# A change to a kernel

A Trainium2 kernel in Tile for eight cores. Each change is traced through the code before it is run; then its result is given, and at the end why.

## The inputs

From the reference program:

~~~python
kernel_name = 'mk_xattn_ffn_d2_seqx_r8_50ddb7'
~~~

The reference program's inputs, by name, type and shape, before any split over the cores:

~~~text
x: bfloat16 [16, 256, 128]
ctx_512: bfloat16 [16, 64, 64]
L0_xattn_Wk: bfloat16 [128, 128]
L0_xattn_bk: bfloat16 [128]
L0_xattn_Wq: bfloat16 [128, 128]
L0_xattn_bq: bfloat16 [128]
L0_xattn_Wv: bfloat16 [128, 128]
L0_xattn_bv: bfloat16 [128]
L0_xattn_Wck: bfloat16 [64, 128]
L0_xattn_bck: bfloat16 [128]
L0_xattn_Wcq: bfloat16 [128, 128]
L0_xattn_bcq: bfloat16 [128]
L0_xattn_Wcv: bfloat16 [64, 128]
L0_xattn_bcv: bfloat16 [128]
L0_xattn_Wp: bfloat16 [128, 128]
L0_xattn_bp: bfloat16 [128]
L0_ffn_Wr: bfloat16 [128, 8]
L0_ffn_br: bfloat16 [8]
L0_ffn_W1: bfloat16 [8, 128, 128]
L0_ffn_b1: bfloat16 [8, 128]
L0_ffn_W2: bfloat16 [8, 128, 128]
L0_ffn_b2: bfloat16 [8, 128]
L1_xattn_Wq: bfloat16 [128, 128]
L1_xattn_bq: bfloat16 [128]
L1_xattn_Wk: bfloat16 [64, 128]
L1_xattn_bk: bfloat16 [128]
L1_xattn_Wv: bfloat16 [64, 128]
L1_xattn_bv: bfloat16 [128]
L1_ffn_wr: bfloat16 [8, 128]
L1_ffn_w1: bfloat16 [8, 128, 512]
L1_ffn_b1: bfloat16 [8, 512]
L1_ffn_w2: bfloat16 [8, 512, 128]
L1_ffn_b2: bfloat16 [8, 128]
~~~

## The kernel

This version passes the check below.

~~~python
import concourse.bass as bass
import concourse.tile as tile
from concourse import mybir
BF = mybir.dt.bfloat16
F32 = mybir.dt.float32
I32 = mybir.dt.int32
U32 = mybir.dt.uint32
ACT = mybir.ActivationFunctionType
ALU = mybir.AluOpType
AX = mybir.AxisListType
ENG = mybir.EngineType
SHARD = ("core_a", "core_b", "hbm")
GROUPS = [list(range(8))]
CAP = 1280.0
SC = float(1.0 / 8.0 ** 0.5)
def input_shard_spec():
    return {"x": (SHARD, None, None), "ctx_512": (SHARD, None, None)}
def kernel(tc, ins, outs):
    nc = tc.nc
    x, ctx = ins["x"], ins["ctx_512"]
    out = outs[0]
    pid = nc.partition_id()
    with (
        tc.tile_pool(name="const", bufs=1) as cp,
        tc.tile_pool(name="work", bufs=2) as wp,
        tc.tile_pool(name="prob", bufs=5) as pp,
        tc.tile_pool(name="hid", bufs=8) as hp_,
        tc.tile_pool(name="big", bufs=2, space=bass.MemoryType.PSUM) as pbig,
        tc.tile_pool(name="acc", bufs=1, space=bass.MemoryType.PSUM) as pacc,
        tc.tile_pool(name="misc", bufs=2, space=bass.MemoryType.PSUM) as pm,
        tc.manual_schedule(engines={ENG.Activation, ENG.Pool, ENG.SP, ENG.PE, ENG.DVE}),
    ):
        x_sb = cp.tile([128, 2, 2, 128], BF, name="x_sb")
        xv = x[:, :, :].rearrange("b (p t) d -> p b t d", t=2)
        def load(name, shape, src, eng):
            t = cp.tile(shape, BF, name=name)
            eng.dma_start(out=t[:], in_=src)
            return t
        def col(key, eng):
            return load("c_" + key, [128, 1], ins[key][:].unsqueeze(1), eng)
        def w0(key, eng, k=128):
            return load("w_" + key, [k, 128], ins["L0_xattn_" + key][:, :], eng)
        SP, AC, GP = nc.sync, nc.scalar, nc.gpsimd
        LNEXP = "natural_log_exp_and_others"
        nc.scalar.preload_act_table_set(LNEXP)
        SP.dma_start(out=x_sb[:], in_=xv)
        w = {}
        w["Wk"] = w0("Wk", AC)
        w["Wq"] = w0("Wq", SP)
        iot = cp.tile([128, 1], I32, name="iot")
        GP.iota(iot[:], pattern=[[0, 1]], base=0, channel_multiplier=1)
        bk = col("L0_xattn_bk", GP)
        ident = cp.tile([128, 128], BF, name="ident")
        GP.memset(ident[:], 0.0)
        GP.affine_select(out=ident[:], in_=ident[:], pattern=[[-1, 128]], compare_op=ALU.not_equal, fill=1.0, base=0, channel_multiplier=1)
        bq = col("L0_xattn_bq", GP)
        w["Wv"] = w0("Wv", SP)
        bvb = load("bvb", [128, 128], ins["L0_xattn_bv"][:].unsqueeze(0).to_broadcast([128, 128]), SP)
        ctx_sb = load("ctx_sb", [128, 64], ctx[:, :, :].rearrange("b k c -> (b k) c"), SP)
        w["Wck"] = w0("Wck", SP, 64)
        w["Wcq"] = w0("Wcq", SP)
        w["Wcv"] = w0("Wcv", SP, 64)
        bck = col("L0_xattn_bck", GP)
        bcq = col("L0_xattn_bcq", GP)
        bcvb = load("bcvb", [128, 128], ins["L0_xattn_bcv"][:].unsqueeze(0).to_broadcast([128, 128]), SP)
        w["Wp"] = w0("Wp", SP)
        bpb = load("bpb", [128, 128], ins["L0_xattn_bp"][:].unsqueeze(0).to_broadcast([128, 128]), SP)
        w1k = load("w1k", [64, 128], ins["L1_xattn_Wk"][:, :], SP)
        w1v = load("w1v", [64, 128], ins["L1_xattn_Wv"][:, :], SP)
        w1q = load("w1q", [128, 128], ins["L1_xattn_Wq"][:, :], SP)
        fWr = load("fWr", [128, 8], ins["L0_ffn_Wr"][:, :], SP)
        br_row = load("br_row", [1, 8], ins["L0_ffn_br"][:].unsqueeze(0), SP)
        fW1 = load("fW1", [128, 8, 128], ins["L0_ffn_W1"][:, :, :].rearrange("e d f -> d e f"), SP)
        fW2 = load("fW2", [128, 8, 128], ins["L0_ffn_W2"][:, :, :].rearrange("e f d -> f e d"), SP)
        wz = cp.tile([128, 512], BF, name="wz")
        nc.vector.memset(wz[:], 0.0)
        eps = cp.tile([128, 1], F32, name="eps")
        nc.vector.memset(eps[:], 1e-5)
        one1 = cp.tile([1, 1], F32, name="one1")
        nc.vector.memset(one1[:], 1.0)
        jm = cp.tile([128, 4], BF, name="jm")
        iof = cp.tile([128, 1], F32, name="iof")
        nc.vector.tensor_scalar(out=iot[:], in0=iot[:], scalar1=31, scalar2=None, op0=ALU.bitwise_and)
        nc.vector.tensor_scalar(out=iot[:], in0=iot[:], scalar1=3, scalar2=None, op0=ALU.arith_shift_right)
        nc.vector.tensor_copy(out=iof[:], in_=iot[:])
        for j in range(4):
            nc.vector.tensor_scalar(out=jm[:, j : j + 1], in0=iof[:], scalar1=float(j), scalar2=None, op0=ALU.is_equal)
        VS = []
        for b in range(2):
            t_ = cp.tile([128, 2, 16, 9], BF, name="VS%d" % b)
            nc.vector.memset(t_[:, :, :, 8:9], 1.0)
            VS.append(t_)
        VC = cp.tile([128, 2, 4, 2, 2, 9], BF, name="VC")
        GP.memset(VC[:], 0.0)
        for u in range(2):
            GP.memset(VC[64 * u : 64 * u + 64, :, :, :, u, 8:9], 1.0)
        h4s = []
        for b in range(2):
            t_ = cp.tile([128, 2, 128], BF, name="h4_%d" % b)
            nc.vector.memset(t_[:, :, 0:1], 1.0)
            h4s.append(t_)
        ones = cp.tile([128, 256], BF, name="ones")
        nc.vector.memset(ones[:], 1.0)
        def warm_in(dst, n):
            for _ in range(n):
                nc.tensor.matmul(dst, lhsT=wz[:, 0:128], rhs=wz[:, 0 : dst.shape[-1]], start=False, stop=True, skip_group_check=True)
        def evac(b, dst, src):
            if b == 0:
                nc.scalar.copy(dst, src)
            else:
                nc.vector.tensor_copy(out=dst, in_=src)
        def stats(src):
            st = wp.tile([128, 2, 6], F32, name="st")
            mv = wp.tile([128, 2, 2], F32, name="mv")
            for t in range(2):
                nc.vector.bn_stats(out=st[:, t, :], in_=src[:, t, :])
            for t in range(2):
                nc.vector.bn_aggr(out=mv[:, t, :], in_=st[:, t, :])
            return mv
        def rstd_(mv):
            lnv = wp.tile([128, 2], F32, name="lnv")
            rs = wp.tile([128, 2], F32, name="rstd")
            nc.scalar.activation(lnv[:], mv[:, :, 1], ACT.Ln, bias=eps[:])
            nc.scalar.activation(rs[:], lnv[:], ACT.Exp, scale=-0.5)
            return rs
        def normal(h, src, mv, rs, lo=0):
            for t in range(2):
                nc.vector.tensor_scalar(out=h[:, t, lo:], in0=src[:, t, lo:], scalar1=mv[:, t, 0:1], scalar2=rs[:, t : t + 1], op0=ALU.subtract, op1=ALU.mult)
        def transposes(h):
            tp = pm.tile([128, 2, 128], BF, name="m")
            for t in range(2):
                nc.tensor.transpose(tp[:, t, :], h[:, t, :], ident[:])
            return tp
        ctxT = cp.tile([64, 128], BF, name="ctxT")
        ctxD = cp.tile([64, 2, 2, 64], BF, name="ctxD")
        kcTm = cp.tile([128, 4, 128], BF, name="kcTm")
        def ctx_1():
            tp = pm.tile([128, 1024], BF, name="m")
            nc.tensor.transpose(tp[0:64, 0:128], ctx_sb[:], ident[:])
            nc.vector.tensor_copy(out=ctxT[:], in_=tp[0:64, 0:128])
            nc.vector.tensor_copy(out=ctxD[:], in_=ctxT[:].rearrange("c (b k) -> c b k", b=2).unsqueeze(2).to_broadcast([64, 2, 2, 64]))
        def ctx_2():
            mp = pm.tile([128, 512], F32, name="m")
            nc.tensor.matmul(mp[:, 0:128], lhsT=w["Wck"][:], rhs=ctxT[:], start=True, stop=True)
            kc = wp.tile([128, 128], BF, name="kc")
            nc.vector.tensor_scalar(out=kc[:], in0=mp[:, 0:128], scalar1=bck[:], scalar2=None, op0=ALU.add)
            for j in range(4):
                nc.vector.tensor_scalar(out=kcTm[:, j, :], in0=kc[:], scalar1=jm[:, j : j + 1], scalar2=None, op0=ALU.mult)
        def ctx_3():
            mp = pm.tile([128, 512], F32, name="m")
            for b in range(2):
                nc.tensor.matmul(mp[:, b * 128 : b * 128 + 128], lhsT=ctxD[:, b, :, :].rearrange("c u k -> c (u k)"), rhs=w["Wcv"][:], start=True, stop=True)
            for b in range(2):
                for u in range(2):
                    rr = slice(64 * u, 64 * u + 64)
                    nc.vector.tensor_tensor(
                        out=VC[rr, b, :, :, u, 0:8],
                        in0=mp[rr, b * 128 : b * 128 + 128].rearrange("p (g u j d) -> p g u j d", g=4, u=2, j=2)[:, :, u],
                        in1=bcvb[rr].rearrange("p (g u j d) -> p g u j d", g=4, u=2, j=2)[:, :, u],
                        op=ALU.add,
                    )
        def front_ln(b):
            xb = x_sb[:, b]
            mv = stats(xb)
            rs = rstd_(mv)
            h = wp.tile([128, 2, 128], BF, name="ha_")
            normal(h, xb, mv, rs)
            return h
        def front_t(b, h):
            tp = transposes(h)
            hT = wp.tile([128, 256], BF, name="hTa")
            nc.vector.tensor_copy(out=hT[:].rearrange("d (p t) -> d t p", t=2), in_=tp[:])
            return hT
        def front_kq(b, hT):
            mk = pm.tile([128, 512], F32, name="m")
            nc.tensor.matmul(mk[:, 0:256], lhsT=w["Wk"][:], rhs=hT[:], start=True, stop=True)
            mq = pm.tile([128, 512], F32, name="m")
            nc.tensor.matmul(mq[:, 0:256], lhsT=w["Wq"][:], rhs=hT[:], start=True, stop=True)
            kTm = wp.tile([128, 4, 256], BF, name="kTm")
            qT = wp.tile([128, 256], BF, name="qT")
            kT = wp.tile([128, 256], BF, name="kT")
            nc.vector.tensor_scalar(out=kT[:], in0=mk[:, 0:256], scalar1=bk[:], scalar2=None, op0=ALU.add)
            if b == 0:
                nc.scalar.activation(qT[:], mq[:, 0:256], ACT.Identity, bias=bq[:])
            else:
                nc.vector.tensor_scalar(out=qT[:], in0=mq[:, 0:256], scalar1=bq[:], scalar2=None, op0=ALU.add)
            for j in range(4):
                nc.vector.tensor_scalar(out=kTm[:, j, :], in0=kT[:], scalar1=jm[:, j : j + 1], scalar2=None, op0=ALU.mult)
            return kTm, qT
        def front_v(b, hT):
            mv_ = pm.tile([128, 512], F32, name="m")
            for t in range(2):
                nc.tensor.matmul(mv_[:, t * 128 : t * 128 + 128], lhsT=hT[:, t * 128 : t * 128 + 128], rhs=w["Wv"][:], start=True, stop=True)
            nc.vector.tensor_tensor(
                out=VS[b][:, :, :, 0:8],
                in0=mv_[:, 0:256].rearrange("p (t h d) -> p t h d", t=2, h=16),
                in1=bvb[:].rearrange("p (h d) -> p h d", h=16).unsqueeze(1).to_broadcast([128, 2, 16, 8]),
                op=ALU.add,
            )
        def front_qc(b, hT):
            mq = pm.tile([128, 512], F32, name="m")
            nc.tensor.matmul(mq[:, 0:256], lhsT=w["Wcq"][:], rhs=hT[:], start=True, stop=True)
            qcT = wp.tile([128, 256], BF, name="qcT")
            nc.vector.tensor_scalar(out=qcT[:], in0=mq[:, 0:256], scalar1=bcq[:], scalar2=None, op0=ALU.add)
            return qcT
        def rg(g):
            return slice(32 * g, 32 * g + 32)
        def scores(b, kind, gp, kTm, qT, qcT):
            s = pbig.tile([128, 2, 512], F32, name="s")
            p = pp.tile([128, 2, 512], BF, name="p")
            if kind[0] == "A":
                for ji in range(2):
                    for gi in range(2):
                        r = rg(2 * gp + gi)
                        nc.tensor.matmul(s[:, gi, ji * 256 : ji * 256 + 256], lhsT=kTm[r, 2 * kind[1] + ji, 0:128], rhs=qT[r, :], start=True, stop=True)
            elif kind[0] == "B":
                for j in range(4):
                    for gi in range(2):
                        r = rg(2 * gp + gi)
                        nc.tensor.matmul(s[:, gi, j * 128 : j * 128 + 128], lhsT=kTm[r, j, 128:256], rhs=qT[r, 128:256], start=True, stop=True)
            else:
                for ji in range(2):
                    for hf in range(2):
                        for gi in range(2):
                            r = rg(2 * gp + gi)
                            nc.tensor.matmul(s[64 * hf : 64 * hf + 64, gi, ji * 256 : ji * 256 + 256], lhsT=kcTm[r, 2 * hf + ji, b * 64 : b * 64 + 64], rhs=qcT[r, :], start=True, stop=True)
            nc.scalar.activation(p[:], s[:], ACT.Exp, scale=SC)
            if kind[0] == "A":
                m = p[:].rearrange("p g (j q) -> p g j q", q=256)[:, :, :, 0:128]
                nc.gpsimd.affine_select(out=m, in_=m, pattern=[[0, 2], [0, 2], [1, 128]], compare_op=ALU.is_ge, fill=0.0, base=0, channel_multiplier=-1)
            elif kind[0] == "B":
                m = p[:].rearrange("p g (j q) -> p g j q", q=128)
                nc.gpsimd.affine_select(out=m, in_=m, pattern=[[0, 2], [0, 4], [1, 128]], compare_op=ALU.is_ge, fill=0.0, base=0, channel_multiplier=-1)
            return p
        def pv(acc, b, kind, gp, p):
            aS = acc["S"][:, 0:288].rearrange("p (t h c) -> p t h c", t=2, c=9) if kind[0] != "C" else None
            aC = acc["C"][:, 0:288].rearrange("p (t g j c) -> p t g j c", t=2, g=4, j=2) if kind[0] == "C" else None
            for gi in range(2):
                g = 2 * gp + gi
                if kind[0] == "A":
                    for ji in range(2):
                        h = 4 * g + 2 * kind[1] + ji
                        for t in range(2):
                            nc.tensor.matmul(aS[:, t, h, :], lhsT=p[:, gi, ji * 256 + t * 128 : ji * 256 + t * 128 + 128], rhs=VS[b][:, 0, h, :], start=(kind[1] == 0 and gp == 0 and gi == 0 and ji == 0 and t == 0), stop=True, skip_group_check=True)
                elif kind[0] == "B":
                    for j in range(4):
                        h = 4 * g + j
                        nc.tensor.matmul(aS[:, 1, h, :], lhsT=p[:, gi, j * 128 : j * 128 + 128], rhs=VS[b][:, 1, h, :], start=False, stop=True, skip_group_check=True)
                else:
                    for ji in range(2):
                        for t in range(2):
                            nc.tensor.matmul(aC[:, t, g, ji, :], lhsT=p[:, gi, ji * 256 + t * 128 : ji * 256 + t * 128 + 128], rhs=VC[:, b, g, ji].rearrange("p u c -> p (u c)"), start=(gp == 0 and gi == 0 and ji == 0 and t == 0), stop=True, skip_group_check=True)
        def new_acc(which):
            return pacc.tile([128, 512], F32, name="acc" + which)
        ORDER = [[("A", 0), ("A", 1), ("C", 0), ("B", 0)], [("C", 0), ("A", 0), ("A", 1), ("B", 0)]]
        x4 = cp.tile([128, 2, 256], BF, name="x4")
        accm = cp.tile([128, 2, 2, 128], F32, name="accm")
        hT4 = cp.tile([128, 512], BF, name="hT4")
        def router0(b):
            aC = accs[b]["C"]
            R0 = wp.tile([1, 16], F32, name="R0")
            nc.vector.reciprocal(out=R0[:], in_=aC[0:1, 0:144].rearrange("p (n c) -> p n c", c=9)[:, :, 8])
            yc0 = wp.tile([1, 128], F32, name="yc0")
            for u in range(2):
                nc.vector.tensor_tensor(
                    out=yc0[:].rearrange("p (g u j d) -> p g u j d", g=4, u=2, j=2)[:, :, u],
                    in0=aC[0:1, 0:144].rearrange("p (g j u c) -> p g u j c", g=4, j=2, c=9)[:, :, u, :, 0:8],
                    in1=R0[:].rearrange("p (g j u) -> p g u j", j=2, u=2)[:, :, u].unsqueeze(3).to_broadcast([1, 4, 2, 8]),
                    op=ALU.mult,
                )
            y0 = wp.tile([1, 128], BF, name="y0")
            nc.vector.tensor_tensor(out=y0[:].rearrange("p (h d) -> p h d", d=8), in0=yc0[:].rearrange("p (h d) -> p h d", d=8), in1=VS[b][0:1, 0, :, 0:8], op=ALU.add)
            yield
            mr = pm.tile([128, 512], F32, name="m")
            nc.tensor.matmul(mr[:, 0:1], lhsT=y0[:], rhs=ones[0:1, 0:1], start=True, stop=True)
            y0T = wp.tile([128, 1], BF, name="y0T")
            nc.vector.tensor_copy(out=y0T[:], in_=mr[:, 0:1])
            yield
            mr = pm.tile([128, 512], F32, name="m")
            nc.tensor.matmul(mr[0:1, 0:128], lhsT=y0T[:], rhs=w["Wp"][:], start=True, stop=True)
            x10 = wp.tile([1, 128], F32, name="x10")
            nc.vector.tensor_add(out=x10[:], in0=mr[0:1, 0:128], in1=xr[0:1, b, 0, :])
            st0 = wp.tile([1, 6], F32, name="st0")
            mv0 = wp.tile([1, 2], F32, name="mv0")
            nc.vector.bn_stats(out=st0[:], in_=x10[:])
            nc.vector.bn_aggr(out=mv0[:], in_=st0[:])
            ln0 = wp.tile([1, 1], F32, name="ln0")
            rs0 = wp.tile([1, 1], F32, name="rs0")
            nc.scalar.activation(ln0[:], mv0[:, 1:2], ACT.Ln, bias=eps[0:1, :])
            nc.scalar.activation(rs0[:], ln0[:], ACT.Exp, scale=-0.5)
            xm0 = wp.tile([1, 128], F32, name="xm0")
            nc.vector.tensor_scalar(out=xm0[:], in0=x10[:], scalar1=mv0[:, 0:1], scalar2=None, op0=ALU.subtract)
            yield
            mr = pm.tile([128, 512], F32, name="m")
            nc.tensor.matmul(mr[:, 0:1], lhsT=xm0[:], rhs=one1[:], start=True, stop=True)
            xm0T = wp.tile([128, 1], F32, name="xm0T")
            nc.vector.tensor_copy(out=xm0T[:], in_=mr[:, 0:1])
            yield
            mr = pm.tile([128, 512], F32, name="m")
            nc.tensor.matmul(mr[0:1, 0:8], lhsT=xm0T[:], rhs=fWrf[:], start=True, stop=True)
            sc = wp.tile([1, 8], F32, name="sc")
            nc.vector.scalar_tensor_tensor(out=sc[:], in0=mr[0:1, 0:8], scalar=rs0[:], in1=brf[:], op0=ALU.mult, op1=ALU.add)
            m8 = wp.tile([1, 8], F32, name="m8")
            i8 = wp.tile([1, 8], U32, name="i8")
            nc.vector.max_with_indices(out_max=m8[:], out_indices=i8[:], in_=sc[:])
            chosen[b] = i8
            yield
        chosen, evs = {}, {}
        def load_choice(b):
            evs[b] = [nc.tensor.value_load(chosen[b][0:1, k : k + 1], min_val=0, max_val=7) for k in range(2)]
        def chain(b, acc):
            aS, aC = acc["S"], acc["C"]
            R = wp.tile([128, 2, 32], F32, name="R")
            yS = wp.tile([128, 2, 128], BF, name="yS")
            yC = wp.tile([128, 2, 128], BF, name="yC")
            nc.vector.reciprocal(out=R[:, 1, :], in_=aC[:, 0:288].rearrange("p (n c) -> p n c", c=9)[:, :, 8])
            for u in range(2):
                nc.vector.tensor_tensor(
                    out=yC[:].rearrange("p t (g u j d) -> p (t g) u j d", g=4, u=2, j=2)[:, :, u],
                    in0=aC[:, 0:288].rearrange("p (n j u c) -> p n u j c", j=2, u=2, c=9)[:, :, u, :, 0:8],
                    in1=R[:, 1, :].rearrange("p (n j u) -> p n u j", j=2, u=2)[:, :, u].unsqueeze(3).to_broadcast([128, 8, 2, 8]),
                    op=ALU.mult,
                )
            yield
            nc.vector.reciprocal(out=R[:, 0, :], in_=aS[:, 0:288].rearrange("p (n c) -> p n c", c=9)[:, :, 8])
            nc.vector.tensor_tensor(out=yS[:].rearrange("p t (h d) -> p (t h) d", d=8), in0=aS[:, 0:288].rearrange("p (n c) -> p n c", c=9)[:, :, 0:8], in1=R[:, 0, :].unsqueeze(2).to_broadcast([128, 32, 8]), op=ALU.mult)
            y = wp.tile([128, 2, 128], BF, name="y")
            nc.vector.tensor_tensor(out=y[:], in0=yS[:], in1=yC[:], op=ALU.add)
            yield
            tp = transposes(y)
            yT = wp.tile([128, 256], BF, name="yT")
            nc.vector.tensor_copy(out=yT[:], in_=tp[:].rearrange("d t p -> d (t p)"))
            yield
            mp = pm.tile([128, 2, 128], F32, name="m")
            for t in range(2):
                nc.tensor.matmul(mp[:, t, :], lhsT=yT[:, t::2], rhs=w["Wp"][:], start=True, stop=True)
            x1 = wp.tile([128, 2, 128], F32, name="x1")
            nc.vector.tensor_add(out=x1[:], in0=mp[:], in1=xr[:, b])
            yield
            mv = stats(x1)
            rs = rstd_(mv)
            h = wp.tile([128, 2, 128], BF, name="hf")
            normal(h, x1, mv, rs)
            yield
            tp = transposes(h)
            hT = wp.tile([128, 256], BF, name="hTf")
            nc.vector.tensor_copy(out=hT[:], in_=tp[:].rearrange("d t p -> d (t p)"))
            yield
            ev = evs[b]
            hp = pm.tile([128, 2, 256], F32, name="m")
            ga = wp.tile([128, 2, 256], BF, name="ga")
            fW1f = fW1[:].rearrange("p e f -> p (e f)")
            fW2f = fW2[:].rearrange("p e f -> p (e f)")
            for k in range(2):
                nc.tensor.matmul(hp[:, k, :], lhsT=fW1f[:, bass.ds(ev[k] * 128, 128)], rhs=hT[:], start=True, stop=False)
                nc.tensor.matmul(hp[:, k, :], lhsT=fb1z[:, bass.ds(ev[k] * 128, 128)], rhs=ones[:], start=False, stop=True)
            yield "gelu"
            nc.scalar.activation(ga[:], hp[:], ACT.Gelu)
            mp = pm.tile([128, 2, 128], F32, name="m")
            for t in range(2):
                for k in range(2):
                    nc.tensor.matmul(mp[:, t, :], lhsT=ones[:, 0:128], rhs=fb2z[:, bass.ds(ev[k] * 128, 128)], start=(t == 0 and k == 0), stop=False, skip_group_check=True)
            for t in range(2):
                for k in range(2):
                    nc.tensor.matmul(mp[:, t, :], lhsT=ga[:, k, t * 128 : t * 128 + 128], rhs=fW2f[:, bass.ds(ev[k] * 128, 128)], start=False, stop=True, skip_group_check=True)
            x2 = wp.tile([128, 2, 128], F32, name="x2")
            nc.vector.scalar_tensor_tensor(out=x2[:], in0=mp[:], scalar=0.5, in1=x1[:], op0=ALU.mult, op1=ALU.add)
            mv = stats(x2)
            yield "postgelu"
            if b == 0:
                nc.scalar.preload_act_table_set(LNEXP)
            rs = rstd_(mv)
            h = wp.tile([128, 2, 128], BF, name="hc")
            normal(h, x2, mv, rs)
            yield
            tp = transposes(h)
            hT = wp.tile([128, 256], BF, name="hTc")
            evac(b, hT[:], tp[:].rearrange("d t p -> d (t p)"))
            yield
            sp = pm.tile([128, 2, 64], F32, name="m")
            for t in range(2):
                nc.tensor.matmul(sp[:, t, :], lhsT=ones[:, 0:128], rhs=crow[:, b * 64 : b * 64 + 64], start=True, stop=False)
                nc.tensor.matmul(sp[:, t, :], lhsT=hT[:, t * 128 : t * 128 + 128], rhs=M1[:, b * 64 : b * 64 + 64], start=False, stop=True)
            nm = wp.tile([128, 2], F32, name="nm")
            nc.vector.tensor_reduce(out=nm[:], in_=sp[:], axis=AX.X, op=ALU.max, negate=True)
            p = wp.tile([128, 2, 64], BF, name="p1")
            L = wp.tile([128, 2], F32, name="L1")
            for t in range(2):
                nc.scalar.activation(p[:, t, :], sp[:, t, :], ACT.Exp, bias=nm[:, t : t + 1], accum_out=L[:, t : t + 1])
            yield
            R1 = wp.tile([128, 2], F32, name="R1")
            nc.vector.reciprocal(out=R1[:], in_=L[:])
            tp = pm.tile([128, 1024], BF, name="m")
            for t in range(2):
                nc.tensor.transpose(tp[0:64, t * 128 : t * 128 + 128], p[:, t, :], ident[:])
            pT = wp.tile([64, 256], BF, name="pT")
            evac(b, pT[:], tp[0:64, 0:256])
            yield
            mp = pm.tile([128, 512], F32, name="m")
            for t in range(2):
                nc.tensor.matmul(mp[:, t * 128 : t * 128 + 128], lhsT=pT[:, t * 128 : t * 128 + 128], rhs=v1[:, b, :], start=True, stop=True)
            x3 = accm[:, b]
            for t in range(2):
                nc.vector.scalar_tensor_tensor(out=x3[:, t, :], in0=mp[:, t * 128 : t * 128 + 128], scalar=R1[:, t : t + 1], in1=x2[:, t, :], op0=ALU.mult, op1=ALU.add)
            mv = stats(x3)
            yield
            rs = rstd_(mv)
            normal(h4s[b], x3, mv, rs, lo=1)
            yield
            tp = transposes(h4s[b])
            nc.vector.tensor_copy(out=hT4[:, b * 256 : b * 256 + 256], in_=tp[:].rearrange("d t p -> d (t p)"))
            yield "end"
        xr = cp.tile([128, 2, 2, 128], F32, name="xr")
        fWrf = cp.tile([128, 8], F32, name="fWrf")
        brf = cp.tile([1, 8], F32, name="brf")
        fb1z = cp.tile([128, 1024], BF, name="fb1z")
        fb2z = cp.tile([128, 1024], BF, name="fb2z")
        k1T = cp.tile([128, 128], BF, name="k1T")
        v1 = cp.tile([64, 2, 128], BF, name="v1")
        w1qT = cp.tile([128, 128], BF, name="w1qT")
        M1 = cp.tile([128, 128], BF, name="M1")
        crow = cp.tile([128, 128], BF, name="crow")
        nc.vector.memset(crow[:], 0.0)
        mw1 = cp.tile([128, 8, 512], BF, name="mw1")
        mw1b = cp.tile([128, 8, 512], BF, name="mw1b")
        mw2 = cp.tile([128, 8, 4, 128], BF, name="mw2")
        wr2 = cp.tile([128, 16], BF, name="wr2")
        tri = cp.tile([128, 128], BF, name="tri")
        io8 = cp.tile([128, 8], F32, name="io8")
        rmask = cp.tile([128, 8, 8], F32, name="rmask")
        GP.memset(fb1z[:], 0.0)
        GP.memset(fb2z[:], 0.0)
        SP.dma_start(out=fb1z[0:1, :], in_=ins["L0_ffn_b1"][:, :].rearrange("e f -> (e f)").unsqueeze(0))
        SP.dma_start(out=fb2z[0:1, :], in_=ins["L0_ffn_b2"][:, :].rearrange("e f -> (e f)").unsqueeze(0))
        b1q = col("L1_xattn_bq", SP)
        b1k = col("L1_xattn_bk", SP)
        bv1b = load("bv1b", [64, 128], ins["L1_xattn_bv"][:].unsqueeze(0).to_broadcast([64, 128]), SP)
        mwr = load("mwr", [8, 128], ins["L1_ffn_wr"][:, :], SP)
        mwrb = load("mwrb", [128, 8], ins["L1_ffn_wr"][:, 0:1].rearrange("e o -> o e").to_broadcast([128, 8]), SP)
        b2sb = load("b2sb", [8, 128], ins["L1_ffn_b2"][:, :], SP)
        for q in range(2):
            es = slice(4 * q, 4 * q + 4)
            SP.dma_start(out=mw1[:, es, :], in_=ins["L1_ffn_w1"][es, :, :].rearrange("e d f -> d e f"))
            SP.dma_start(out=mw1b[:, es, :], in_=ins["L1_ffn_w1"][es, 0:1, :].rearrange("e o f -> o e f").to_broadcast([128, 4, 512]))
        for q in range(2):
            es = slice(4 * q, 4 * q + 4)
            SP.dma_start(out=mw2[:, es, :, :], in_=ins["L1_ffn_w2"][es, :, :].rearrange("e (c f) d -> f e c d", f=128))
        def late_x():
            for b in range(2):
                GP.tensor_tensor(out=xr[:, b], in0=x_sb[:, b], in1=bpb[:].unsqueeze(1).to_broadcast([128, 2, 128]), op=ALU.add)
            nc.vector.tensor_copy(out=fWrf[:], in_=fWr[:])
            nc.vector.tensor_copy(out=brf[:], in_=br_row[:])
        def late_l1a():
            mp = pm.tile([128, 512], F32, name="m")
            nc.tensor.matmul(mp[:, 0:128], lhsT=w1k[:], rhs=ctxT[:], start=True, stop=True)
            nc.vector.tensor_scalar(out=k1T[:], in0=mp[:, 0:128], scalar1=b1k[:], scalar2=None, op0=ALU.add)
            tp = pm.tile([128, 1024], BF, name="m")
            nc.tensor.transpose(tp[:, 0:128], w1q[:], ident[:])
            nc.vector.tensor_copy(out=w1qT[:], in_=tp[:, 0:128])
        def late_l1b():
            mp = pm.tile([128, 512], F32, name="m")
            for b in range(2):
                nc.tensor.matmul(mp[0:64, b * 128 : b * 128 + 128], lhsT=ctxT[:, b * 64 : b * 64 + 64], rhs=w1v[:], start=True, stop=True)
            nc.vector.tensor_tensor(out=v1[:], in0=mp[0:64, 0:256].rearrange("p (b d) -> p b d", b=2), in1=bv1b[:].unsqueeze(1).to_broadcast([64, 2, 128]), op=ALU.add)
        def late_l1c():
            mp = pm.tile([128, 512], F32, name="m")
            nc.tensor.matmul(mp[:, 0:128], lhsT=w1qT[:], rhs=k1T[:], start=True, stop=True)
            nc.tensor.matmul(mp[0:1, 128:256], lhsT=b1q[:], rhs=k1T[:], start=True, stop=True)
            nc.vector.tensor_copy(out=M1[:], in_=mp[:, 0:128])
            nc.vector.tensor_copy(out=crow[0:1, :], in_=mp[0:1, 128:256])
        def late_router():
            tp = pm.tile([128, 1024], BF, name="m")
            nc.tensor.transpose(tp[:, 0:8], mwr[:, :], ident[0:8, 0:8])
            wrd = wp.tile([128, 8], F32, name="wrd")
            nc.vector.tensor_tensor(out=wrd[:], in0=tp[:, 0:8], in1=mwrb[:], op=ALU.subtract)
            nc.vector.tensor_copy(out=wr2[:, 0:8], in_=wrd[:])
            nc.vector.tensor_tensor(out=wr2[:, 8:16], in0=wrd[:], in1=wr2[:, 0:8], op=ALU.subtract)
        def late_w1(e):
            GP.tensor_tensor(out=mw1[:, e, :], in0=mw1[:, e, :], in1=mw1b[:, e, :], op=ALU.subtract)
        def late_pool():
            GP.memset(tri[:], 1.0)
            GP.affine_select(out=tri[:], in_=tri[:], pattern=[[1, 128]], compare_op=ALU.is_gt, fill=0.0, base=0, channel_multiplier=-1)
            GP.iota(io8[:], pattern=[[1, 8]], base=0, channel_multiplier=0, allow_small_or_imprecise_dtypes=True)
            GP.memset(rmask[:], 1.0)
            GP.affine_select(out=rmask[:], in_=rmask[:], pattern=[[1, 8], [-1, 8]], compare_op=ALU.is_gt, fill=0.0, base=0, channel_multiplier=0)
        fr = [{}, {}]
        def do_t(b):
            fr[b]["hT"] = front_t(b, fr[b]["h"])
        def do_kq(b):
            fr[b]["kTm"], fr[b]["qT"] = front_kq(b, fr[b]["hT"])
        def do_qc(b):
            fr[b]["qcT"] = front_qc(b, fr[b]["hT"])
        wt = pbig.tile([128, 2, 512], F32, name="s")
        for i in range(10):
            nc.tensor.matmul(wt[:, i % 2, :], lhsT=wz[:, 0:128], rhs=wz[:], start=True, stop=True, skip_group_check=True)
        fr[0]["h"] = front_ln(0)
        do_t(0)
        for i in range(2):
            nc.tensor.matmul(wt[:, i % 2, :], lhsT=wz[:, 0:128], rhs=wz[:], start=True, stop=True, skip_group_check=True)
        do_kq(0)
        fr[1]["h"] = front_ln(1)
        accs, gens = [None, None], [None, None]
        r0 = [None, None]
        def start_chain(b):
            gens[b] = chain(b, accs[b])
            next(gens[b])
        def start_r0(b):
            r0[b] = router0(b)
            next(r0[b])
        def step(b):
            return lambda: next(gens[b])
        def rstep(b):
            return lambda: next(r0[b])
        work = {
            0: [lambda: front_v(0, fr[0]["hT"]), ctx_1],
            1: [lambda: do_qc(0), ctx_2],
            2: [ctx_3, late_x],
            3: [lambda: do_t(1)],
            4: [lambda: do_qc(1)],
            5: [lambda: do_kq(1)],
            6: [lambda: front_v(1, fr[1]["hT"])],
            8: [lambda: start_r0(0), lambda: start_chain(0)],
            9: [rstep(0)],
            10: [step(0), rstep(0)],
            11: [step(0), rstep(0)],
            12: [lambda: start_r0(1), step(0), rstep(0)],
            13: [rstep(1), step(0)],
            14: [rstep(1), lambda: start_chain(1), step(0)],
            15: [rstep(1)],
            16: [rstep(1)],
        }
        LP = 2
        chunks = [(b, kind, gp) for b in range(2) for kind in ORDER[b] for gp in range(2)]
        ps = []
        n_ch = len(chunks)
        accs = [{}, {}]
        for i in range(n_ch + 1 + LP):
            if i < n_ch:
                b, kind, gp = chunks[i]
                ps.append(scores(b, kind, gp, fr[b]["kTm"], fr[b]["qT"], fr[b].get("qcT")))
            k = i - 1
            if k < 0:
                continue
            for f in work.get(k, []):
                f()
            j = k - LP
            if 0 <= j < n_ch:
                b, kind, gp = chunks[j]
                which = "C" if kind[0] == "C" else "S"
                if which not in accs[b]:
                    accs[b][which] = new_acc(which)
                pv(accs[b], b, kind, gp, ps[j])
        late_l1a()
        late_l1b()
        load_choice(0)
        load_choice(1)
        late_pool()
        next(gens[1])
        for e in range(8):
            late_w1(e)
        SP.dma_start(out=mw1[0:1, :, :], in_=ins["L1_ffn_b1"][:, :].unsqueeze(0))
        wt2 = pbig.tile([128, 2, 512], F32, name="s")
        nc.tensor.matmul(wt2[:, 0, :], lhsT=wz[:, 0:128], rhs=wz[:], start=True, stop=True, skip_group_check=True)
        r = None
        while r != "gelu":
            r = next(gens[0])
        r = None
        while r != "gelu":
            r = next(gens[1])
        next(gens[0])
        next(gens[1])
        late_l1c()
        late_router()
        while True:
            a_ = next(gens[0])
            b_ = next(gens[1])
            if b_ == "end":
                break
        NE = 8
        units = [(b, e) for b in range(2) for e in range(NE)]
        has = {}
        def w1_unit(u):
            b, e = units[u]
            s = pbig.tile([128, 4, 256], F32, name="s")
            ha = hp_.tile([128, 4, 256], BF, name="ha")
            for c in range(4):
                nc.tensor.matmul(s[:, c, :], lhsT=mw1[:, e, c * 128 : c * 128 + 128], rhs=hT4[:, b * 256 : b * 256 + 256], start=True, stop=True)
            nc.scalar.activation(ha[:], s[:], ACT.Gelu_apprx_tanh)
            has[u] = ha
        def w2_unit(u):
            b, e = units[u]
            ha = has.pop(u)
            yp = (pacc.tile([128, 2, 128], F32, name="accS" if u % 4 == 0 else "accC") if u % 2 == 0 else pm.tile([128, 2, 128], F32, name="m"))
            for t in range(2):
                for c in range(4):
                    nc.tensor.matmul(yp[:, t, :], lhsT=ha[:, c, t * 128 : t * 128 + 128], rhs=mw2[:, e, c, :], start=(c == 0), stop=(c == 3))
            for t in range(2):
                o = x4[:, b, t * 128 : t * 128 + 128] if e == NE - 1 else accm[:, b, t, :]
                nc.vector.scalar_tensor_tensor(out=o, in0=yp[:, t, :], scalar=gt[:, 2 * b + t, e : e + 1], in1=accm[:, b, t, :], op0=ALU.mult, op1=ALU.add)
        w1_unit(0)
        lg = pm.tile([128, 4, 16], F32, name="m")
        for t in range(4):
            nc.tensor.matmul(lg[:, t, :], lhsT=hT4[:, t * 128 : t * 128 + 128], rhs=wr2[:], start=True, stop=True)
        w1_unit(1)
        lgs = cp.tile([128, 4, 8], F32, name="lgs")
        lgh = cp.tile([128, 4, 8], F32, name="lgh")
        nc.vector.tensor_copy(out=lgh[:], in_=lg[:, :, 0:8])
        nc.vector.tensor_tensor(out=lgs[:], in0=lg[:, :, 8:16], in1=lgh[:], op=ALU.add)
        m8 = cp.tile([128, 4, 8], F32, name="m8r")
        i8 = cp.tile([128, 4, 8], U32, name="i8r")
        for t in range(4):
            nc.vector.max_with_indices(out_max=m8[:, t, :], out_indices=i8[:, t, :], in_=lgs[:, t, :])
        i8f = cp.tile([128, 4, 2], F32, name="i8f")
        nc.vector.tensor_copy(out=i8f[:], in_=i8[:, :, 0:2])
        oh = [cp.tile([128, 4, 8], F32, name="oh%d" % k) for k in range(2)]
        for k in range(2):
            nc.vector.tensor_tensor(out=oh[k][:], in0=io8[:].unsqueeze(1).to_broadcast([128, 4, 8]), in1=i8f[:, :, k : k + 1].to_broadcast([128, 4, 8]), op=ALU.is_equal)
        mk = cp.tile([128, 2, 2, 8], F32, name="mk")
        nc.vector.tensor_add(out=mk[:].rearrange("p b t e -> p (b t) e"), in0=oh[0][:], in1=oh[1][:])
        ms = cp.tile([128, 2, 8], BF, name="ms")
        nc.vector.tensor_add(out=ms[:], in0=mk[:, :, 0, :], in1=mk[:, :, 1, :])
        w1_unit(2)
        cnt_p = pm.tile([128, 3, 8], F32, name="m")
        nc.tensor.matmul(cnt_p[:, 2, :], lhsT=ones[:, 0:128], rhs=ms[:, 0, :], start=True, stop=False)
        nc.tensor.matmul(cnt_p[:, 2, :], lhsT=ones[:, 0:128], rhs=ms[:, 1, :], start=False, stop=True)
        nc.tensor.matmul(cnt_p[:, 0, :], lhsT=tri[:], rhs=ms[:, 0, :], start=True, stop=True)
        nc.tensor.matmul(cnt_p[:, 1, :], lhsT=tri[:], rhs=ms[:, 1, :], start=True, stop=False)
        nc.tensor.matmul(cnt_p[:, 1, :], lhsT=ones[:, 0:128], rhs=ms[:, 0, :], start=False, stop=True)
        mine = cp.tile([128, 8], F32, name="mine")
        nc.vector.tensor_copy(out=mine[:], in_=cnt_p[:, 2, :])
        allc = cp.tile([128, 8, 8], F32, name="allc")
        with tc.collective(replica_groups=GROUPS, shared_outs=[allc[:]], sems=1) as cc:
            (rv,) = cc.sems
            inc = cc.remote_dma_broadcast_einops(allc[:], mine[:], remote_sem=rv, repeat="R p f -> S p R f")
            cc.wait_inc(rv, inc, acquire=[allc[:]])
        pos = cp.tile([128, 2, 2, 8], F32, name="pos")
        nc.vector.tensor_copy(out=pos[:, :, 0, :], in_=cnt_p[:, 0:2, :])
        nc.vector.tensor_add(out=pos[:, :, 1, :], in0=pos[:, :, 0, :], in1=mk[:, :, 0, :])
        dd = cp.tile([128, 4], F32, name="dd")
        nc.vector.tensor_sub(out=dd[:], in0=m8[:, :, 0], in1=m8[:, :, 1])
        th = cp.tile([128, 4], F32, name="th")
        nc.scalar.activation(th[:], dd[:], ACT.Tanh, scale=0.5)
        g0_ = cp.tile([128, 4], F32, name="g0")
        g1_ = cp.tile([128, 4], F32, name="g1")
        nc.vector.tensor_scalar(out=g0_[:], in0=th[:], scalar1=0.5, scalar2=0.5, op0=ALU.mult, op1=ALU.add)
        nc.vector.tensor_scalar(out=g1_[:], in0=th[:], scalar1=-0.5, scalar2=0.5, op0=ALU.mult, op1=ALU.add)
        gt = cp.tile([128, 4, 8], F32, name="gt")
        gt1 = cp.tile([128, 4, 8], F32, name="gt1")
        nc.vector.tensor_tensor(out=gt[:], in0=oh[0][:], in1=g0_[:].unsqueeze(2).to_broadcast([128, 4, 8]), op=ALU.mult)
        nc.vector.tensor_tensor(out=gt1[:], in0=oh[1][:], in1=g1_[:].unsqueeze(2).to_broadcast([128, 4, 8]), op=ALU.mult)
        nc.vector.tensor_add(out=gt[:], in0=gt[:], in1=gt1[:])
        am = cp.tile([128, 8, 8], F32, name="am")
        nc.vector.tensor_tensor(out=am[:], in0=allc[:], in1=rmask[:].rearrange("p r q -> p (r q)")[:, bass.ds(pid * 8, 8)].unsqueeze(2).to_broadcast([128, 8, 8]), op=ALU.mult)
        base = cp.tile([128, 8], F32, name="base")
        nc.vector.tensor_reduce(out=base[:], in_=am[:].rearrange("p r e -> p e r"), axis=AX.X, op=ALU.add)
        posf = pos[:].rearrange("p b t e -> p (b t) e")
        nc.vector.tensor_tensor(out=posf, in0=posf, in1=base[:].unsqueeze(1).to_broadcast([128, 4, 8]), op=ALU.add)
        nc.vector.scalar_tensor_tensor(out=gt[:], in0=posf, scalar=CAP, in1=gt[:], op0=ALU.is_lt, op1=ALU.mult)
        gtb = cp.tile([128, 4, 8], BF, name="gtb")
        nc.vector.tensor_copy(out=gtb[:], in_=gt[:])
        ov = out[:, :, :].rearrange("(r b) (p t) d -> p b r (t d)", r=8, t=2)
        def gather(b):
            every = cp.tile([128, 8, 256], BF, name="every%d" % b)
            with tc.collective(replica_groups=GROUPS, shared_outs=[every[:]], sems=1) as cc:
                (rv,) = cc.sems
                inc = cc.remote_dma_broadcast_einops(every[:], x4[:, b, :], remote_sem=rv, repeat="R p f -> S p R f")
                cc.wait_inc(rv, inc, acquire=[every[:]])
            for q in range(2):
                SP.dma_start(out=ov[:, b, 4 * q : 4 * q + 4], in_=every[:, 4 * q : 4 * q + 4, :])
        def b2_bias():
            tp = pm.tile([128, 1024], BF, name="m")
            for t in range(4):
                nc.tensor.transpose(tp[0:8, t * 128 : t * 128 + 128], gtb[:, t, :], ident[:])
            gT = cp.tile([8, 512], BF, name="gT")
            nc.vector.tensor_copy(out=gT[:], in_=tp[0:8, 0:512])
            mp = pm.tile([128, 4, 128], F32, name="m")
            for t in range(4):
                nc.tensor.matmul(mp[:, t, :], lhsT=gT[:, t * 128 : t * 128 + 128], rhs=b2sb[:], start=True, stop=True)
            am_ = accm[:].rearrange("p b t d -> p (b t d)")
            nc.vector.tensor_tensor(out=am_, in0=mp[:].rearrange("p t d -> p (t d)"), in1=am_, op=ALU.add)
        LAG = 3
        n = len(units)
        for u in range(LAG, n + LAG):
            if u < n:
                w1_unit(u)
            w2_unit(u - LAG)
            if u - LAG == 5:
                b2_bias()
            if u - LAG == NE - 1:
                gather(0)
        gather(1)
~~~

## The check

Each version is built for the chip and then run in the instruction-level simulator with its race detector on. The run must end, and the outputs must be finite and agree with the reference within bounds. A version can fail by a data race, a semaphore race, a deadlock, NaN or inf, wrong values, a read of memory that it has not written, or a refusal by the build. The simulator fills memory that was never written with NaN and refuses most reads of bytes that still belong to an earlier tile. Tile gives a tile its slot at its first write; tiles of one tag take their slots in the order in which the code first writes them, while other ready work may be reordered; a deadlock over slots is found when the kernel is built.

## Change 1, to the kernel above

~~~diff
--- before.py
+++ after.py
@@ -339,6 +339,8 @@
             yield
             mv = stats(x1)
             rs = rstd_(mv)
+            if b == 1:
+                yield
             h = wp.tile([128, 2, 128], BF, name="hf")
             normal(h, x1, mv, rs)
             yield
@@ -354,12 +356,12 @@
             for k in range(2):
                 nc.tensor.matmul(hp[:, k, :], lhsT=fW1f[:, bass.ds(ev[k] * 128, 128)], rhs=hT[:], start=True, stop=False)
                 nc.tensor.matmul(hp[:, k, :], lhsT=fb1z[:, bass.ds(ev[k] * 128, 128)], rhs=ones[:], start=False, stop=True)
+            mp = pm.tile([128, 2, 128], F32, name="m")
+            for t in range(2):
+                for k in range(2):
+                    nc.tensor.matmul(mp[:, t, :], lhsT=ones[:, 0:128], rhs=fb2z[:, bass.ds(ev[k] * 128, 128)], start=(t == 0 and k == 0), stop=False, skip_group_check=True)
             yield "gelu"
             nc.scalar.activation(ga[:], hp[:], ACT.Gelu)
-            mp = pm.tile([128, 2, 128], F32, name="m")
-            for t in range(2):
-                for k in range(2):
-                    nc.tensor.matmul(mp[:, t, :], lhsT=ones[:, 0:128], rhs=fb2z[:, bass.ds(ev[k] * 128, 128)], start=(t == 0 and k == 0), stop=False, skip_group_check=True)
             for t in range(2):
                 for k in range(2):
                     nc.tensor.matmul(mp[:, t, :], lhsT=ga[:, k, t * 128 : t * 128 + 128], rhs=fW2f[:, bass.ds(ev[k] * 128, 128)], start=False, stop=True, skip_group_check=True)
@@ -526,8 +528,6 @@
             12: [lambda: start_r0(1), step(0), rstep(0)],
             13: [rstep(1), step(0)],
             14: [rstep(1), lambda: start_chain(1), step(0)],
-            15: [rstep(1)],
-            16: [rstep(1)],
         }
         LP = 2
         chunks = [(b, kind, gp) for b in range(2) for kind in ORDER[b] for gp in range(2)]
@@ -550,32 +550,34 @@
                 if which not in accs[b]:
                     accs[b][which] = new_acc(which)
                 pv(accs[b], b, kind, gp, ps[j])
-        late_l1a()
-        late_l1b()
+        next(gens[1])
         load_choice(0)
-        load_choice(1)
+        next(r0[1])
+        next(gens[1])
+        next(r0[1])
         late_pool()
-        next(gens[1])
         for e in range(8):
             late_w1(e)
         SP.dma_start(out=mw1[0:1, :, :], in_=ins["L1_ffn_b1"][:, :].unsqueeze(0))
-        wt2 = pbig.tile([128, 2, 512], F32, name="s")
-        nc.tensor.matmul(wt2[:, 0, :], lhsT=wz[:, 0:128], rhs=wz[:], start=True, stop=True, skip_group_check=True)
-        r = None
-        while r != "gelu":
-            r = next(gens[0])
-        r = None
-        while r != "gelu":
-            r = next(gens[1])
+        late_l1a()
+        next(gens[1])
+        next(gens[1])
         next(gens[0])
-        next(gens[1])
+        load_choice(1)
+        late_l1b()
         late_l1c()
         late_router()
+        next(gens[1])
+        next(gens[1])
+        assert next(gens[1]) == "gelu"
+        for lead in range(2):
+            next(gens[0])
         while True:
-            a_ = next(gens[0])
-            b_ = next(gens[1])
-            if b_ == "end":
+            next(gens[1])
+            if next(gens[0]) == "end":
                 break
+        for lead in range(2):
+            next(gens[1])
         NE = 8
         units = [(b, e) for b in range(2) for e in range(NE)]
         has = {}
~~~

### Trace

1. Hunks in diff order.
 - Hunk 1, `if b == 1: yield` after `rs = rstd_(mv)`: one extra stage in chain 1 and no new tile. `mv` and `rstd` (pool `work`, 2 slots) stay live across it.
 - Hunk 2: the tile `mp = pm.tile([128, 2, 128], F32, name="m")` and its four bias matmuls move from after `yield "gelu"` to before it. Tag "m" of pool `misc`, 2 PSUM slots.
 - Hunk 3: work items 15 and 16, the last two stages of router 1, leave the loop.
 - Hunk 4: the tail is reordered. It touches tag "m", `evs`, `chosen`, the "s" tile `wt2` (removed) and the lockstep of the two generators.

2. Stage numbers for `chain`: S1 yC, S2 y, S3 transpose y, S4 x1, S5 normal (for b=1 split into S5a stats/rstd and S5b normal), S6 transpose h, S7 hp (now with the mp bias, yields "gelu"), S8 Gelu and x2 ("postgelu"), S9 rstd, S10 hTc, S11 sp, S12 pT, S13 x3, S14 h4, S15 hT4 ("end"). In the loop, chain 0 gets S1 at k=8, then S2, S3, S4, S5 and S6 at k=10 to 14. Chain 1 gets S1 at k=14.

3. Do the generator counts fit? Chain 1 in the tail: S2, S3, then after `late_l1a()` S4 and S5a, then S5b, S6 and S7, so `assert next(gens[1]) == "gelu"` holds. Chain 0: S7 at `next(gens[0])`, S8 and S9 in `for lead in range(2)`, then S10 to S15 in six trips of the `while`. Those trips give chain 1 S8 to S13, and the last loop gives it S14 and S15. No StopIteration and no skipped stage.

4. Is `chosen[1]` set before its use? Router 1 runs stages 1, 2 and 3 at k=12, 13 and 14. The two `next(r0[1])` calls run stages 4 and 5, and stage 5 sets `chosen[b] = i8`. `load_choice(1)` comes later, and chain 1 reads `evs[1]` only in S7. `load_choice(0)` precedes chain 0's S7, and `chosen[0]` was set at k=12. This closes.

5. Do the moved late blocks have their inputs? `late_l1b` reads `ctxT`, written in `ctx_1`. `late_l1c` reads `w1qT` and `k1T`, written in `late_l1a` ahead of it. `M1`, `crow` and `v1` are first read in S11 and S13, after all of them. Nothing is read before it is written.

6. Do the `work` tiles of chain 1 survive the extra yield? Between S5a and S5b stand chain 0's S7, `load_choice(1)` and three late blocks. None allocates `mv` or `rstd`; `late_router` takes only `wrd`. This closes too.

7. Now tag "m" with two slots. Before chain 0's S7, every "m" tile is written and evacuated inside one stage: router stages 4 and 5, S3, the two tiles of `late_l1a`, and S4. Both slots can therefore come free. S7 of chain 0 then writes `hp` (call it hp0) and the moved `mp` (mp0). Both remain live at the yield.
 - hp0 is released after `nc.scalar.activation(ga[:], hp[:], ACT.Gelu)`, in S8.
 - mp0 is released after the x2 `scalar_tensor_tensor` in S8, which needs the four PE matmuls with `lhsT=ga[...]`, also S8.
 Occupancy: 2 of 2.

8. Does `late_l1b` stall for good on its "m" tile? Its matmul waits on PE for hp0 or mp0. On ScalarE the instructions before chain 0's Gelu are chain 1's S5a Ln and Exp, whose inputs come from S4, already ahead on PE. S5b, S6, S7 and the late blocks put nothing on ScalarE here. So Gelu 0 runs while PE stands, hp0 frees, and `late_l1b` takes that slot. Its DVE read gives it back. Not a hang yet.

9. `late_l1c`, `late_router` and chain 1's S6 follow, each with one "m" tile. If slots come from the free ones, each reuses the slot just freed, since DVE evacuates every one of them without needing a later PE instruction. mp0 still holds the other slot.

10. Chain 1's S7 is the next place. hp1 takes the only free slot: occupancy mp0 and hp1, 2 of 2. Then comes `mp = pm.tile([128, 2, 128], F32, name="m")` for chain 1 (mp1), whose first bias matmul needs a third. Two ways could free one.
 - mp0: needs x2 of chain 0, which needs the `ga` matmuls of chain 0. Those are issued by `for lead in range(2): next(gens[0])`, after `assert next(gens[1]) == "gelu"`, so they stand behind mp1's bias matmul on PE.
 - hp1: needs Gelu of chain 1, issued by the first `next(gens[1])` of the `while`. On ScalarE it stands behind chain 0's S9 Ln and Exp, which need `stats(x2)`, and so the same `ga` matmuls.
 Both ways lead back to PE instructions behind the blocked one.

11. Could the order of PE be altered to break this? The kernel opens `tc.manual_schedule(engines={ENG.Activation, ENG.Pool, ENG.SP, ENG.PE, ENG.DVE})`, which names all five engines, so the written order is taken as the queue order. The Trainium skill (TensorE page) says that MATMULs start and complete in program order and only LDWEIGHTS may be pulled ahead; the hardware will not pass the blocked bias matmul either. Had the scheduler been free to move the `ga` matmuls forward, the cycle would open; the name and use of the context argue against it.

12. Does the unmodified sequence have the same need? There mp0 was allocated after Gelu 0, so hp0 and hp1 were the only two held at the second "gelu", and Gelu 0 came next on ScalarE, freeing hp0 for mp0. The move by hunk 2 raises the simultaneous need from two to three (mp0, hp1, mp1).

13. Remaining places. The accumulation flags of `mp` still clear once, at t=0, k=0, and Tile gives each live PSUM tile its own bank, so hp's `start=True` does not touch mp's bits. `wt2` had no reader, and removing it drops only warm-up work. Chain 1's Gelu now falls after the `preload_act_table_set(LNEXP)` of chain 0; the ScalarE page says the compiler's back end places a load before each activation that needs one. That is secondary to step 10.

14. Weighing: the cycle of step 10 holds on every schedule that keeps the written engine order, and no data access is met wrong before it. The forecast is a deadlock over the two "m" slots, found when the kernel is built. The remaining doubt is whether the scheduler may hoist chain 0's `ga` matmuls past chain 1's bias matmuls.

Verdict before the run: it deadlocks (chance of passing: 9 in 100).

### Result

The version deadlocked.

~~~text
concourse.bass_interp.DeadlockException: Deadlock detected!
Tile m_893 (needed by I-894, InstMatmult from kernel.py::362) is waiting for a slot of tag 'm' (without tag= or offset=, a tile's tag is its name) of pool 'misc' (bufs=2); all of that tag's slots are held by m_841, m_887.
If the tiles on a line above must be live at the same time, raise bufs= for their tag or give some of them another tag.
Core 0, ins I-895, InstMatmult from kernel.py::362 deadlocked waiting for instruction I-894, InstMatmult from kernel.py::362 to start in instruction I-895
Core 0, ins I-896, InstMatmult from kernel.py::362 deadlocked waiting for instruction I-895, InstMatmult from kernel.py::362 to start in instruction I-896
Core 0, ins I-899, InstMatmult from kernel.py::367 deadlocked waiting for instruction I-897, InstMatmult from kernel.py::362 to start in instruction I-899
Core 0, ins I-900, InstMatmult from kernel.py::367 deadlocked waiting for instruction I-899, InstMatmult from kernel.py::367 to start in instruction I-900
Core 0, ins I-901, InstMatmult from kernel.py::367 deadlocked waiting for instruction I-900, InstMatmult from kernel.py::367 to start in instruction I-901
Core 0, ins I-904, InstTensorScalarPtr from kernel.py::369 deadlocked waiting for instruction I-902, InstMatmult from kernels/ti
~~~

## Trying a fix

Step 10 found this. `m_893` is mp1; its holders are m_841 (mp0) and m_887 (hp1). I-894, line 362, is mp1's first bias matmul; I-899 to I-901, line 367, are chain 0's `ga` matmuls behind it. The patch puts chain 0's "postgelu" stage ahead of chain 1's "gelu" stage.

~~~diff
--- before.py
+++ after.py
@@ -570,7 +570,7 @@
         next(gens[1])
         next(gens[1])
+        next(gens[0])
         assert next(gens[1]) == "gelu"
-        for lead in range(2):
-            next(gens[0])
+        next(gens[0])
         while True:
             next(gens[1])
~~~

Chain 0's `ga` matmuls and x2 now precede hp1 and mp1, so mp0 frees its slot and two slots of tag 'm' suffice. Afterwards Gelu of chain 1 frees hp1 for the S10 transposes of chain 0; its inputs need no later PE work. Stage counts stay the same, and `mv`, `rstd`, `x1` and `x2` keep at most two live tiles. A fault hidden behind the deadlock is the remaining risk, and a small one. Chance of passing: 90 in 100.

The patched version passed the check.

The run confirms that the deadlock is gone and that two slots suffice; the patched version was not run on a chip. The patch cures the fault and keeps the moved bias matmuls in both chains. It gives up having chain 1's S7 on PE ahead of chain 0's `ga` matmuls. Another place to mend is chain 1's `mp`, whose allocation and bias matmuls could stay after its `yield "gelu"`.

## Why change 1 failed

By the check's rule, Tile gives a tile its slot at its first write. That write must therefore not stand ahead, on an in-order queue, of the work that frees the slot. Before the change, `mp` was first written after its own chain's Gelu had been issued. Only the two `hp` tiles were then held at the second "gelu", and Gelu of chain 0 needed no later PE work to free one.

On a chip. The build stops while the instructions are being ordered, so no program exists and nothing reaches a chip.

The trace in hindsight. The forecast of a deadlock was right, and by the real cause: step 10 decided it, and step 12 gives the rise from two live tiles to three.

Step 11 rested on a reading of `manual_schedule`, whose implementation is not printed. The message settles that doubt for this build, since I-899 is ordered behind I-897 and was not hoisted. The `LNEXP` preload ahead of chain 1's Gelu, set aside in step 13, also stands in the patched version, which passes. The same holds for the removed `wt2`.

To carry over. When an allocation moves ahead of a yield in interleaved generators, count the tiles of its tag that all generators hold at that yield. Where they fill its slots, check that at least one of them can be released without any instruction that stands behind the next tile's first write on an in-order queue. A release written later on another engine is safe if nothing that it waits for stands behind that write.
